# Two-layer GRU plus MoE kernel: ordering of the tensor engine's recurrent matmuls at a chunk's first step

A Trainium2 kernel in raw Bass, reviewed for correctness before it was run.

## The reference

~~~python
import numpy as np
import jax
import jax.numpy as jnp
def _softmax(x, axis=-1):
    return jax.nn.softmax(x, axis=axis)
def _gelu(x):
    return jax.nn.gelu(x, approximate=True)
def _silu(x):
    return jax.nn.silu(x)
def _sigmoid(x):
    return jax.nn.sigmoid(x)
def _layernorm(x, axis=-1, eps=1e-05):
    m = jnp.mean(x, axis=axis, keepdims=True)
    v = jnp.var(x, axis=axis, keepdims=True)
    return (x - m) / jnp.sqrt(v + eps)
def _scatter_add(tgt, idx, src, axis=0):
    return tgt.at[idx].add(src)
def _segment_sum(src, seg, n):
    return jax.ops.segment_sum(src, seg, n)
kernel_name = 'mk_cond_resid_d2_seqx_r4_e79b26'
def setup_inputs(seed: int=0):
    np.random.seed(seed)
    _w = jnp.asarray
    def _rec_inputs():
        import jax
        import jax.numpy as jnp
        _rk = jax.random.key(seed)
        x = -0.0003929 + 0.9999 * jax.random.normal(jax.random.fold_in(_rk, 1), (2, 1024, 256), jnp.float32)
        _lenS = 1024 - jax.random.randint(jax.random.fold_in(_rk, 7), (2,), 0, max(1, 1024 // 4) + 1, jnp.int32)
        _lenS2 = 1024 - jax.random.randint(jax.random.fold_in(_rk, 8), (2,), 0, max(1, 1024 // 4) + 1, jnp.int32)
        cond_1024 = 0.00513981 + 1.0024 * jax.random.normal(jax.random.fold_in(_rk, 11), (2, 256), jnp.float32)
        return (x, cond_1024)
    x, cond_1024 = _rec_inputs()
    def _L0_cond_setup():
        import jax, jax.numpy as jnp
        import numpy as np
        EMBED = 256
        HID = 256
        B, T = (32, 128)
        def _gru_layer(x, Wih, Whh, bih, bhh):
            H = Whh.shape[1]
            xg = jnp.einsum('bti,gi->tbg', x, Wih) + bih
            def step(h, xt):
                hg = h @ Whh.T + bhh
                xr, xz, xn = jnp.split(xt, 3, axis=-1)
                hr, hz, hn = jnp.split(hg, 3, axis=-1)
                r = jax.nn.sigmoid(xr + hr)
                z = jax.nn.sigmoid(xz + hz)
                n = jnp.tanh(xn + r * hn)
                h_new = (1.0 - z) * n + z * h
                return (h_new, h_new)
            h0 = jnp.zeros((x.shape[0], H), dtype=x.dtype)
            _, ys = jax.lax.scan(step, h0, xg)
            return jnp.transpose(ys, (1, 0, 2))
        key = jax.random.key(seed)
        ks = jax.random.split(key, 16)
        s_in = 1.0 / np.sqrt(EMBED)
        s_h = 1.0 / np.sqrt(HID)
        return {'x': jax.random.normal(ks[0], (B, T, EMBED), jnp.float32), 'context': jax.random.normal(ks[1], (B, HID), jnp.float32), 'W_in': jax.random.uniform(ks[2], (HID, EMBED), jnp.float32, -s_in, s_in), 'b_in': jax.random.uniform(ks[3], (HID,), jnp.float32, -s_in, s_in), 'Wih0': jax.random.uniform(ks[4], (3 * HID, HID), jnp.float32, -s_h, s_h), 'Whh0': jax.random.uniform(ks[5], (3 * HID, HID), jnp.float32, -s_h, s_h), 'bih0': jax.random.uniform(ks[6], (3 * HID,), jnp.float32, -s_h, s_h), 'bhh0': jax.random.uniform(ks[7], (3 * HID,), jnp.float32, -s_h, s_h), 'Wih1': jax.random.uniform(ks[8], (3 * HID, HID), jnp.float32, -s_h, s_h), 'Whh1': jax.random.uniform(ks[9], (3 * HID, HID), jnp.float32, -s_h, s_h), 'bih1': jax.random.uniform(ks[10], (3 * HID,), jnp.float32, -s_h, s_h), 'bhh1': jax.random.uniform(ks[11], (3 * HID,), jnp.float32, -s_h, s_h), 'W_out': jax.random.uniform(ks[12], (EMBED, HID), jnp.float32, -s_h, s_h), 'b_out': jax.random.uniform(ks[13], (EMBED,), jnp.float32, -s_h, s_h), 'W_gate': jax.random.uniform(ks[14], (HID, HID), jnp.float32, -s_h, s_h), 'b_gate': jax.random.uniform(ks[15], (HID,), jnp.float32, -s_h, s_h)}
    _L0_cond_all = _L0_cond_setup()
    _L0_cond_in = {k: v for k, v in _L0_cond_all.items() if k in ('W_in', 'b_in', 'Wih0', 'Whh0', 'bih0', 'bhh0', 'Wih1', 'Whh1', 'bih1', 'bhh1', 'W_out', 'b_out', 'W_gate', 'b_gate')}
    del _L0_cond_all
    def _L1_cond_setup():
        import jax, jax.numpy as jnp
        import numpy as np
        D, HS, HE, E, K = (256, 512, 256, 8, 2)
        B, T = (4, 256)
        N_SHARED = 1
        key = jax.random.key(seed)
        ks = jax.random.split(key, 9)
        g = lambda k, shape, s: jax.random.normal(k, shape, jnp.float32) * s
        return {'x': g(ks[0], (B, T, D), 1.0), 't_emb': g(ks[1], (B, D), 1.0), 'router_W': g(ks[2], (2 * D, E), 0.01), 'router_bias': jnp.zeros((E,), jnp.float32), 'w1': g(ks[3], (D, HS), 0.02), 'w3': g(ks[4], (D, HS), 0.02), 'w2': g(ks[5], (HS, D), 0.02), 'W1e': g(ks[6], (E, D, HE), 0.02), 'W2e': g(ks[7], (E, HE, D), 0.02)}
    _L1_cond_all = _L1_cond_setup()
    _L1_cond_in = {k: v for k, v in _L1_cond_all.items() if k in ('router_W', 'router_bias', 'w1', 'w3', 'w2', 'W1e', 'W2e')}
    del _L1_cond_all
    return {'x': x, 'cond_1024': cond_1024, 'L0_cond_W_in': _L0_cond_in['W_in'], 'L0_cond_b_in': _L0_cond_in['b_in'], 'L0_cond_Wih0': _L0_cond_in['Wih0'], 'L0_cond_Whh0': _L0_cond_in['Whh0'], 'L0_cond_bih0': _L0_cond_in['bih0'], 'L0_cond_bhh0': _L0_cond_in['bhh0'], 'L0_cond_Wih1': _L0_cond_in['Wih1'], 'L0_cond_Whh1': _L0_cond_in['Whh1'], 'L0_cond_bih1': _L0_cond_in['bih1'], 'L0_cond_bhh1': _L0_cond_in['bhh1'], 'L0_cond_W_out': _L0_cond_in['W_out'], 'L0_cond_b_out': _L0_cond_in['b_out'], 'L0_cond_W_gate': _L0_cond_in['W_gate'], 'L0_cond_b_gate': _L0_cond_in['b_gate'], 'L1_cond_router_W': _L1_cond_in['router_W'], 'L1_cond_router_bias': _L1_cond_in['router_bias'], 'L1_cond_w1': _L1_cond_in['w1'], 'L1_cond_w3': _L1_cond_in['w3'], 'L1_cond_w2': _L1_cond_in['w2'], 'L1_cond_W1e': _L1_cond_in['W1e'], 'L1_cond_W2e': _L1_cond_in['W2e']}
def reference(x, cond_1024, L0_cond_W_in, L0_cond_b_in, L0_cond_Wih0, L0_cond_Whh0, L0_cond_bih0, L0_cond_bhh0, L0_cond_Wih1, L0_cond_Whh1, L0_cond_bih1, L0_cond_bhh1, L0_cond_W_out, L0_cond_b_out, L0_cond_W_gate, L0_cond_b_gate, L1_cond_router_W, L1_cond_router_bias, L1_cond_w1, L1_cond_w3, L1_cond_w2, L1_cond_W1e, L1_cond_W2e):
    import jax
    import jax.numpy as jnp
    def _L0_cond_ref(x, context, W_in, b_in, Wih0, Whh0, bih0, bhh0, Wih1, Whh1, bih1, bhh1, W_out, b_out, W_gate, b_gate):
        import jax, jax.numpy as jnp
        import numpy as np
        EMBED = 256
        HID = 256
        B, T = (32, 128)
        def _gru_layer(x, Wih, Whh, bih, bhh):
            H = Whh.shape[1]
            xg = jnp.einsum('bti,gi->tbg', x, Wih) + bih
            def step(h, xt):
                hg = h @ Whh.T + bhh
                xr, xz, xn = jnp.split(xt, 3, axis=-1)
                hr, hz, hn = jnp.split(hg, 3, axis=-1)
                r = jax.nn.sigmoid(xr + hr)
                z = jax.nn.sigmoid(xz + hz)
                n = jnp.tanh(xn + r * hn)
                h_new = (1.0 - z) * n + z * h
                return (h_new, h_new)
            h0 = jnp.zeros((x.shape[0], H), dtype=x.dtype)
            _, ys = jax.lax.scan(step, h0, xg)
            return jnp.transpose(ys, (1, 0, 2))
        ctx = context[:, None, :]
        mixed = jnp.tanh(jnp.einsum('bte,he->bth', x, W_in) + b_in + ctx)
        h1 = _gru_layer(mixed, Wih0, Whh0, bih0, bhh0)
        h2 = _gru_layer(h1, Wih1, Whh1, bih1, bhh1)
        gate = jax.nn.sigmoid(jnp.einsum('bh,gh->bg', context, W_gate) + b_gate)
        gated = gate[:, None, :] * h2 + h2
        return jnp.einsum('bth,eh->bte', gated, W_out) + b_out
    def _L1_cond_ref(x, t_emb, router_W, router_bias, w1, w3, w2, W1e, W2e):
        import jax, jax.numpy as jnp
        import numpy as np
        D, HS, HE, E, K = (256, 512, 256, 8, 2)
        B, T = (4, 256)
        N_SHARED = 1
        Bb, Tt, C = x.shape
        xf = x.reshape(-1, C)
        tf = jnp.broadcast_to(t_emb[:, None, :], (Bb, Tt, C)).reshape(-1, C)
        N = xf.shape[0]
        shared = jax.nn.silu(xf @ w1) * (xf @ w3) @ w2
        s = jax.nn.sigmoid((jnp.concatenate([xf, tf], axis=-1) @ router_W).astype(jnp.float32))
        sel_scores = s + router_bias
        _, topk_idx = jax.lax.top_k(sel_scores, K)
        s_sel = jnp.take_along_axis(s, topk_idx, axis=1)
        denom = s_sel.sum(axis=1, keepdims=True)
        gates = jnp.where(denom > 1e-09, s_sel / (denom + 1e-09), 1.0 / K).astype(x.dtype)
        combine = jnp.zeros((N, E), x.dtype).at[jnp.arange(N)[:, None], topk_idx].add(gates)
        h = jax.nn.gelu(jnp.einsum('nc,ech->enh', xf, W1e), approximate=False)
        y = jnp.einsum('enh,ehc->enc', h, W2e)
        routed = jnp.einsum('ne,enc->nc', combine, y)
        return ((shared + routed) / (N_SHARED + K)).reshape(Bb, Tt, C)
    x = x + _L0_cond_ref(x, cond_1024, L0_cond_W_in, L0_cond_b_in, L0_cond_Wih0, L0_cond_Whh0, L0_cond_bih0, L0_cond_bhh0, L0_cond_Wih1, L0_cond_Whh1, L0_cond_bih1, L0_cond_bhh1, L0_cond_W_out, L0_cond_b_out, L0_cond_W_gate, L0_cond_b_gate)
    x = x + _L1_cond_ref(x, cond_1024, L1_cond_router_W, L1_cond_router_bias, L1_cond_w1, L1_cond_w3, L1_cond_w2, L1_cond_W1e, L1_cond_W2e)
    return x
_drawn_inputs = setup_inputs
def setup_inputs(seed=0):
    import zlib
    import numpy as np
    out = dict(_drawn_inputs(seed))
    spreads = {'L1_cond_router_bias': (0.0, 0.587)}
    factors = {'L0_cond_b_in': 8.0,
     'L0_cond_bih0': 3.219,
     'L0_cond_bhh0': 8.0,
     'L0_cond_bhh1': 3.757,
     'L0_cond_W_gate': 3.904,
     'L0_cond_b_gate': 60.505,
     'L1_cond_router_W': 8.0,
     'L1_cond_w1': 7.059,
     'L1_cond_w3': 6.929,
     'L1_cond_w2': 6.919,
     'L1_cond_W1e': 4.468,
     'L1_cond_W2e': 4.341}
    for name, (base, spread) in spreads.items():
        noise = np.random.default_rng([zlib.crc32(name.encode()), seed]).standard_normal(out[name].shape)
        drawn = base * np.exp(spread * noise) if base else spread * noise
        out[name] = jnp.asarray(drawn.astype(out[name].dtype))
    for name, factor in factors.items():
        out[name] = (out[name] * factor).astype(out[name].dtype)
    return out
~~~

## The kernel before

This version failed with a data race:

~~~text
PsumBankConflict: PSUM bank conflict (core 0): DVE READ(bank0) and the earlier PE WRITE(bank0) both use PSUM bank 0, partitions 0-31, and nothing orders them: the earlier instruction is PE instruction #33 and engine DVE is only synchronized with PE instructions through #28. Two engines may not access one 2048-byte PSUM bank within the same 32-partition quadrant at the same time, reads included and whether or not their bytes overlap (here partitions 0-31 on PE and 0-127 on DVE): the bank is one single-ported RAM per partition and the hardware does not arbitrate. On trn2 the NEFF runs to completion and NRT reports TRAINIUM_NC_ERROR_TYPE_PSUM_COLLISION (NRT_EXEC_COMPLETED_WITH_ERR, code 1004), a colliding read can return corrupted data and a colliding Activation or DVE write is mostly dropped; measured for every pairing of a PE write, an Activation read or write and a DVE read or write in one block, clean across quadrants and across banks. Order the two with a semaphore wait, or put them on different banks. (neuron-cc's scheduler fences such pairs, in a pass concourse does not run; Tile serializes the accesses to each PSUM bank.)
Prior Instruction I-185 :  PE Matmult out=[dt.float32@bank0_set:[[512, 32], [1, 192]]] in=[dt.float32@w_h0_set+768:[[1536, 128], [1, 192]], dt.float32@slots0_set+3:[[2176, 128], [4, 32]]] start_tensor_calc=False stop_tensor_calc=False tile_size=(128, 32) tile_position=(0, 0) 
[cut]
~~~

~~~python
from contextlib import ExitStack
import concourse.bass as bass
from concourse import mybir
from concourse.alu_op_type import AluOpType as ALU
ACT = mybir.ActivationFunctionType
AX = mybir.AxisListType
F32 = mybir.dt.float32
P = 128
B, T, D = 2, 1024, 256
KT = D // P
NQ = 4
U = D // NQ
UB = U // 32
NGATE = 4
CH = 16
ROWS = CH * B
BODY = 2 * CH
NBODY = T // BODY
LAG = CH + 4
PITCH = ROWS * 4
DIAG = PITCH + B * 4
HS, E, HE = 512, 8, 256
TB = 512
NTB = B * T // TB
SH, EX = HS // P, E * HE // P
class Order:
    def __init__(self, names):
        self.value = {n: i + 1 for i, n in enumerate(names)}
    def at(self, name):
        return self.value[name]
DVE_STEP = ("r_t", "hnz_t", "pre_n", "zh", "h")
ACT_STEP = ("r", "z", "omz", "n")
def dve_at(j, what):
    return len(DVE_STEP) * j + DVE_STEP.index(what) + 1
def act_at(j, what):
    return len(ACT_STEP) * j + ACT_STEP.index(what) + 1
def gru_moe_kernel(nc, a, out):
    with ExitStack() as ctx:
        def sb(name, *shape):
            return ctx.enter_context(nc.sbuf_tensor(name, list(shape), F32))
        def sem(name):
            return ctx.enter_context(nc.semaphore(name))
        w_in = sb("w_in", P, KT, D)
        w_x = [sb(f"w_x{l}", P, KT, NQ, 3 * U) for l in range(2)]
        w_h = [sb(f"w_h{l}", P, KT, NQ, 3 * U) for l in range(2)]
        w_b = [sb(f"w_b{l}", P, NQ, NGATE * U) for l in range(2)]
        w_out = sb("w_out", P, KT, D)
        w_gate = sb("w_gate", P, KT, D)
        w_r = sb("w_r", P, 2 * KT, E)
        w_1 = sb("w_1", P, KT, HS)
        w_3 = sb("w_3", P, KT, HS)
        w_2 = sb("w_2", P, SH, D)
        w_1e = sb("w_1e", P, E, KT, HE)
        w_2e = sb("w_2e", P, E, KT, D)
        b_in = sb("b_in", P, KT)
        b_out = sb("b_out", P, KT)
        b_gate = sb("b_gate", P, KT)
        b_r = sb("b_r", E, 1)
        cond = sb("cond", P, KT, B)
        ones = sb("ones", P, ROWS)
        x_t = sb("x_t", P, KT, T * B)
        mixed = sb("mixed", P, KT, T * B + ROWS)
        hist = sb("hist", P, KT, ROWS + T * B)
        in_bias = sb("in_bias", P, KT, B)
        gate1 = sb("gate1", P, KT, B)
        stage = [sb(f"stage{l}", P, KT, ROWS) for l in range(2)]
        slots = [sb(f"slots{l}", P, CH * DIAG) for l in range(2)]
        r_pre = [sb(f"r_pre{l}", P, ROWS, UB) for l in range(2)]
        hnz = [[sb(f"hnz{l}_{p}", P, 2, ROWS, UB, 2) for p in range(2)] for l in range(2)]
        f_r = [sb(f"f_r{l}", P, B * UB, 2) for l in range(2)]
        v_n = [sb(f"v_n{l}", P, B * UB, 2) for l in range(2)]
        f_z = [sb(f"f_z{l}", P, B * UB, 2) for l in range(2)]
        t_h = [sb(f"t_h{l}", P, B * UB, 2) for l in range(2)]
        z_s = [sb(f"z_s{l}", P, B * UB) for l in range(2)]
        banks = [ctx.enter_context(nc.psum_tensor(f"bank{i}", [P, TB], F32)) for i in range(8)]
        gates = [[banks[2 * l + p] for p in range(2)] for l in range(2)]
        s_ld = sem("s_ld")
        s_ld2 = sem("s_ld2")
        s_set = sem("s_set")
        s_bias = sem("s_bias")
        s_pick = sem("s_pick")
        s_tail = sem("s_tail")
        s_mps = sem("s_mps")
        s_mix = sem("s_mix")
        s_stg = sem("s_stg")
        s_x0 = sem("s_x0")
        s_hist = sem("s_hist")
        KINDS = ("pe", "dve", "act", "pool", "x", "xn", "go")
        sets = [[{k: sem(f"s_{k}{l}_{p}") for k in KINDS} for p in range(2)] for l in range(2)]
        def set_range(l, p):
            nums = [s.num for s in sets[l][p].values()]
            assert nums == list(range(nums[0], nums[0] + len(nums)))
            return range(nums[0], nums[0] + len(nums))
        c_pe, c_act, c_dve, c_out, c_go = (sem(f"c_{n}") for n in ("pe", "act", "dve", "out", "go"))
        assert [c.num for c in (c_pe, c_act, c_dve, c_out)] == list(range(c_pe.num, c_pe.num + 4))
        first_loads = [(w_in, "w_in"), (b_in, "b_in"), (cond, "cond"), (x_t, "x_t"),
                       (w_x[0], "w_x0"), (w_h[0], "w_h0"), (w_x[1], "w_x1"), (w_h[1], "w_h1")]
        late_loads = [(w_out, "w_out"), (w_gate, "w_gate"), (w_r, "w_r"), (w_1, "w_1"), (w_3, "w_3"), (w_2, "w_2"),
                      (w_1e, "w_1e"), (w_2e, "w_2e"), (b_out, "b_out"), (b_gate, "b_gate"), (b_r, "b_r")]
        NSET = 5 + 2 * 5
        def slot_state(l, j):
            return slots[l][:, j * DIAG:j * DIAG + B * 4].rearrange("p (c e) -> p c e", e=2)
        def slot_tile(l, j, kt):
            at = j * PITCH + kt * 2 + 1
            return slots[l][:, at:at + (ROWS - 1) * 4 + 1:4]
        def schedule(s0, n):
            for s in range(s0, s0 + n):
                yield s, (s if s < T else None), (s - LAG if 0 <= s - LAG < T else None)
        def project(pe, l, p, piece, last=None):
            ps = gates[l][p]
            for g in range(NQ):
                rows = ps[32 * g:32 * g + 32, :]
                if piece == 0:
                    mm = pe.matmul(rows[:, 0:NGATE * U], ones[:, :], w_b[l][:, g, :], start=True, stop=False,
                                   tile_position=(0, 32 * g), skip_group_check=True)
                else:
                    mm = pe.matmul(rows[:, U:NGATE * U], stage[l][:, piece - 1, :], w_x[l][:, piece - 1, g, :],
                                   start=False, stop=False, tile_position=(0, 32 * g), skip_group_check=True)
            if last is not None:
                mm.then_inc(last, 1)
        def recur(pe, l, t):
            p, j = t // CH % 2, t % CH
            s = sets[l][p]
            if j == 0 and t >= CH:
                pe.wait_ge(sets[l][1 - p]["go"], 1)
            if j:
                pe.wait_ge(s["dve"], dve_at(j - 1, "h"))
            elif t >= CH:
                pe.wait_ge(sets[l][1 - p]["dve"], dve_at(CH - 1, "h"))
            for kt in range(KT):
                for g in range(NQ):
                    mm = pe.matmul(gates[l][p][32 * g:32 * g + 32, 0:3 * U], slot_tile(l, j, kt), w_h[l][:, kt, g, :],
                                   start=False, stop=False, tile_position=(0, 32 * g), skip_group_check=True)
            mm.then_inc(s["pe"], 1)
        def pe_slots(pe, s0, n):
            for s, t0, t1 in schedule(s0, n):
                c, j = divmod(s, CH)
                p = c % 2
                if t0 is not None:
                    recur(pe, 0, t0)
                elif j == 0:
                    pe.wait_ge(sets[0][1 - p]["go"], 1)
                if s >= CH and j < 3:
                    if j == 0:
                        pe.wait_ge(sets[0][p]["pool"], 1)
                    project(pe, 1, 1 - p, j, sets[1][p]["x"] if j == 2 else None)
                if t0 is not None and j in (6, 8, 10):
                    if j == 6:
                        pe.wait_ge(sets[0][p]["pool"], 2)
                    project(pe, 0, 1 - p, (j - 6) // 2, sets[0][p]["x"] if j == 10 else None)
                if t1 is not None:
                    recur(pe, 1, t1)
        def blocks(ap):
            return ap.rearrange("p (b i) -> p b i", i=32)
        def turn_xn(v, l, p):
            v.transpose(hnz[l][p][:, 0, :, :, 1].rearrange("p i b -> p b i"), blocks(gates[l][p][:, 3 * U:4 * U]))\
                .then_inc(sets[l][1 - p]["xn"], 1)
        def dve_head(v, l, t):
            p, j = t // CH % 2, t % CH
            s = sets[l][p]
            if j == 0:
                if t >= CH:
                    v.wait_ge(sets[l][1 - p]["go"], 1)
                v.wait_ge(sets[l][1 - p]["xn"], 1)
            v.wait_ge(s["pe"], j + 1)
            v.transpose(r_pre[l][:].rearrange("p i b -> p b i"), blocks(gates[l][p][:, 2 * U:3 * U])).then_inc(s["dve"], 1)
        def dve_pre(v, l, t):
            p, j = t // CH % 2, t % CH
            s = sets[l][p]
            v.transpose(hnz[l][p][:].rearrange("p g i b e -> p e g b i")[:, 0],
                        gates[l][p][:, 0:2 * U].rearrange("p (g b i) -> p g b i", g=2, i=32)).then_inc(s["dve"], 1)
            v.wait_ge(s["dve"], dve_at(j, "hnz_t"))
            v.wait_ge(s["act"], act_at(j, "r"))
            pairs = hnz[l][p][:, 0, B * j:B * j + B].rearrange("p i b e -> p (i b e)")
            v.tensor_tensor_scan(flat(v_n[l]), flat(f_r[l]), pairs, 0.0, ALU.mult, ALU.add).then_inc(s["dve"], 1)
        def flat(t):
            return t[:].rearrange("p c e -> p (c e)")
        def dve_zh(v, l, t):
            p, j = t // CH % 2, t % CH
            s = sets[l][p]
            v.wait_ge(s["act"], act_at(j, "z"))
            v.tensor_tensor(t_h[l][:, :, 1], z_s[l][:], slot_state(l, j)[:, :, 1], ALU.mult).then_inc(s["dve"], 1)
        def dve_h(v, l, t):
            p, j = t // CH % 2, t % CH
            s = sets[l][p]
            v.wait_ge(s["dve"], dve_at(j, "zh"))
            if j == 0:
                v.wait_ge(s["pool"], 1)
            v.wait_ge(s["act"], act_at(j, "n"))
            v.tensor_tensor_scan(slot_state(l, (j + 1) % CH).rearrange("p c e -> p (c e)"), flat(f_z[l]), flat(t_h[l]),
                                 0.0, ALU.mult, ALU.add).then_inc(s["dve"], 1)
        def dve_slots(v, s0, n, tail=True):
            for s, t0, t1 in schedule(s0, n):
                c, j = divmod(s, CH)
                p = c % 2
                before = t1 - 1 if t1 else None if t1 == 0 or s < LAG else T - 1
                if t0 is not None:
                    dve_head(v, 0, t0)
                if before is not None:
                    dve_h(v, 1, before)
                if t0 is not None:
                    dve_pre(v, 0, t0)
                    dve_zh(v, 0, t0)
                    if j == 12:
                        v.wait_ge(sets[0][p]["x"], 1)
                        turn_xn(v, 0, 1 - p)
                if s >= CH and j == 3:
                    v.wait_ge(sets[1][p]["x"], 1)
                    turn_xn(v, 1, 1 - p)
                if t1 is not None:
                    dve_head(v, 1, t1)
                if t0 is not None:
                    dve_h(v, 0, t0)
                if t1 is not None:
                    dve_pre(v, 1, t1)
                    dve_zh(v, 1, t1)
        def act_step(act, l, t):
            p, j = t // CH % 2, t % CH
            s = sets[l][p]
            if j == 0 and t >= CH:
                act.wait_ge(sets[l][1 - p]["go"], 1)
            act.wait_ge(s["dve"], dve_at(j, "r_t"))
            own = r_pre[l][:, B * j:B * j + B, :].rearrange("p i b -> p (i b)")
            act.activation(f_r[l][:, :, 1], own, ACT.Sigmoid).then_inc(s["act"], 1)
            act.wait_ge(s["dve"], dve_at(j, "hnz_t"))
            own = hnz[l][p][:, 1, B * j:B * j + B, :, 0].rearrange("p i b -> p (i b)")
            act.activation(z_s[l][:], own, ACT.Sigmoid).then_inc(s["act"], 1)
            act.activation(f_z[l][:, :, 1], own, ACT.Sigmoid, scale=-1.0).then_inc(s["act"], 1)
            act.wait_ge(s["dve"], dve_at(j, "pre_n"))
            act.activation(t_h[l][:, :, 0], v_n[l][:, :, 1], ACT.Tanh).then_inc(s["act"], 1)
        def act_slots(act, s0, n):
            for s, t0, t1 in schedule(s0, n):
                if t0 is not None:
                    act_step(act, 0, t0)
                if t1 is not None:
                    act_step(act, 1, t1)
        def read_out(pool, l, dst, done):
            by = slots[l][:].rearrange("p (j r) -> p j r", r=DIAG)
            view = dst.rearrange("p k (j b) -> p k j b", b=B)
            for kt in range(KT):
                own = by[:, :, 0:B * 4].rearrange("p j (b k e) -> p j b k e", b=B, e=2)[:, :, :, kt, 1]
                pool.tensor_copy(view[:, kt, 0:CH - 1], own[:, 1:CH])
                last = pool.tensor_copy(view[:, kt, CH - 1], own[:, 0])
            last.then_inc(done, 1)
        def pool_slots(pool, s0, n, where):
            for s, t0, t1 in schedule(s0, n):
                c, j = divmod(s, CH)
                p = c % 2
                if j == 0:
                    if s >= CH:
                        pool.wait_ge(sets[0][1 - p]["go"], 1)
                        pool.wait_ge(sets[0][1 - p]["dve"], dve_at(CH - 1, "h"))
                    read_out(pool, 0, stage[1][:], sets[0][p]["pool"])
                    if t0 is not None:
                        pool.tensor_copy(stage[0][:], mixed[:, :, where(c + 1)]).then_inc(sets[0][p]["pool"], 1)
                if t1 is not None and t1 % CH == 0:
                    cb = t1 // CH
                    pb = cb % 2
                    if t1 >= CH:
                        pool.wait_ge(sets[1][1 - pb]["go"], 1)
                        pool.wait_ge(sets[1][1 - pb]["dve"], dve_at(CH - 1, "h"))
                    read_out(pool, 1, hist[:, :, where(cb)], sets[1][pb]["pool"])
        def sp_slots(sp, s0, n):
            for s, t0, t1 in schedule(s0, n):
                for l, t in ((0, t0), (1, t1)):
                    if t is not None and t % CH == 0:
                        p = t // CH % 2
                        now = sets[l][p]
                        for k in ("pe", "dve", "act"):
                            sp.wait_ge(now[k], 1)
                        sp.wait_ge(now["pool"], 2 - l)
                        sp.sem_clear(set_range(l, 1 - p))
                        sp.sem_inc(now["go"], 1)
        UNITS = [("s", u) for u in range(SH)] + [("e", u) for u in range(EX)]
        H_BANKS = [banks[i] for i in (2, 3, 4, 5)]
        ACC = [banks[0], banks[1]]
        C_BANKS = [banks[6], banks[7]]
        gated = sb("gated", P, KT, TB)
        x2 = sb("x2", P, KT, TB)
        y = sb("y", P, KT, TB)
        scores = sb("scores", 32, 2, TB)
        by_tok = sb("by_tok", 32, 2, TB // 32, 32)
        gt = sb("gt", 32, TB // 32, E, E)
        ge = sb("ge", 32, TB // 32, E, E)
        lower = sb("lower", 32, E, E)
        rank = sb("rank", 32, TB // 32, E)
        mask = sb("mask", 32, TB // 32, E)
        sel = sb("sel", 32, TB // 32, E)
        denom = sb("denom", 32, TB // 32)
        big = sb("big", 32, TB // 32)
        recip = sb("recip", 32, TB // 32)
        half = sb("half", 32, TB // 32)
        comb = sb("comb", 32, TB // 32, 32)
        comb_t = sb("comb_t", 32, TB)
        pick = sb("pick", 32, E, P)
        act_t = [sb(f"act_t{i}", P, TB) for i in range(2)]
        mid = [sb(f"mid{i}", P, TB) for i in range(2)]
        hid = [sb(f"hid{i}", P, TB) for i in range(3)]
        r_bias = sb("r_bias", E, B)
        gsig = sb("gsig", P, KT, B)
        pe_order = Order(["out0", "out1", "route"] + [("up", u) for u in range(SH + EX)][:2]
                         + sum([[("up", u), ("down", u - 2)] for u in range(2, SH + EX)], [])
                         + [("down", SH + EX - 2), ("down", SH + EX - 1)])
        act_order = Order(["score0", "score1"] + [("act", u) for u in range(SH + EX)])
        DVE_ROUTE = ["gated", "x20", "x21", "sel_s", "tok0", "tok1", "gt", "ge", "d", "dl", "rk", "rank", "mask", "sel",
                     "denom", "big", "dplus", "recip", "r_half", "half", "w_sel", "w_tie", "comb", "comb_t"]
        dve_names = ["gated", "x20", "x21"]
        for u in range(SH):
            dve_names += [("mid", u), ("hid", u)]
        dve_names += DVE_ROUTE[3:]
        for u in range(SH, SH + EX):
            dve_names += [("mid", u), ("hid", u)]
        dve_names += ["y0", "y1"]
        dve_order = Order(dve_names)
        block = ctx.enter_context(nc.Block())
        @block.sync
        def _(sp):
            for t, name in first_loads:
                sp.dma_start(t[:], a[name]).then_inc(s_ld, 16)
            for l in range(2):
                sp.wait_ge(s_set, NSET)
                sp.dma_start(w_b[l][0:1, :, U:NGATE * U], a[f"b_x{l}"]).then_inc(s_ld, 16)
                sp.dma_start(w_b[l][1:2, :, 0:3 * U], a[f"b_h{l}"]).then_inc(s_ld, 16)
            for t, name in late_loads:
                sp.dma_start(t[:], a[name]).then_inc(s_ld2, 16)
            sp_slots(sp, 0, BODY)
            with sp.Fori(1, NBODY):
                sp_slots(sp, BODY, BODY)
            with sp.Fori(0, NTB) as k:
                for i, (c, n) in enumerate(((c_pe, pe_order), (c_act, act_order), (c_dve, dve_order))):
                    sp.wait_ge(c, len(n.value))
                sp.dma_start(out[:, :, bass.ds(k * TB, TB)], y[:]).then_inc(c_out, 16)
                sp.wait_ge(c_out, 16)
                sp.sem_clear(range(c_pe.num, c_pe.num + 4))
                sp.sem_inc(c_go, 1)
        @block.tensor
        def _(pe):
            pe.wait_ge(s_ld, 16 * (len(first_loads) + 4))
            pe.wait_ge(s_set, NSET)
            for i in range(NTB * KT):
                nb, m = divmod(i, KT)
                if i >= 4:
                    pe.wait_ge(s_mix, B * (i - 3))
                for kt in range(KT):
                    mm = pe.matmul(banks[4 + i % 4][:], w_in[:, kt, m * P:(m + 1) * P], x_t[:, kt, nb * TB:(nb + 1) * TB],
                                   start=(kt == 0), stop=(kt == KT - 1))
                mm.then_inc(s_mps, 1)
            pe.wait_ge(s_stg, 1)
            for piece in range(3):
                project(pe, 0, 0, piece, s_x0 if piece == 2 else None)
            pe_slots(pe, 0, BODY)
            with pe.Fori(1, NBODY):
                pe_slots(pe, BODY, BODY)
            pe_slots(pe, T, LAG)
            pe.wait_ge(s_ld2, 16 * len(late_loads))
            pe.wait_ge(s_pick, 1)
            pe.wait_ge(s_hist, 1)
            for m in range(KT):
                for kt in range(KT):
                    pe.matmul(banks[4][:, B * m:B * m + B], w_gate[:, kt, m * P:(m + 1) * P], cond[:, kt, :],
                              start=(kt == 0), stop=(kt == KT - 1))
            for kt in range(KT):
                mm = pe.matmul(banks[5][0:E, 0:B], w_r[:, KT + kt, :], cond[:, kt, :], start=(kt == 0), stop=(kt == KT - 1))
            mm.then_inc(s_mps, 1)
            with pe.Fori(0, NTB) as k:
                pe.wait_ge(c_go, k + 1)
                pe.wait_ge(c_dve, dve_order.at("gated"))
                for m in range(KT):
                    for kt in range(KT):
                        mm = pe.matmul(H_BANKS[m][:], w_out[:, kt, m * P:(m + 1) * P], gated[:, kt, :],
                                       start=(kt == 0), stop=(kt == KT - 1))
                    mm.then_inc(c_pe, 1)
                pe.wait_ge(c_dve, dve_order.at("x21"))
                for kt in range(KT):
                    mm = pe.matmul(C_BANKS[0][0:E, :], w_r[:, kt, :], x2[:, kt, :], start=(kt == 0), stop=(kt == KT - 1))
                mm.then_inc(c_pe, 1)
                def up(u):
                    kind, i = UNITS[u]
                    if kind == "s":
                        if u >= 2:
                            pe.wait_ge(c_dve, dve_order.at(("hid", u - 2)))
                        for w, bank in ((w_1, H_BANKS[2 * (u % 2)]), (w_3, H_BANKS[2 * (u % 2) + 1])):
                            for kt in range(KT):
                                mm = pe.matmul(bank[:], w[:, kt, i * P:(i + 1) * P], x2[:, kt, :],
                                               start=(kt == 0), stop=(kt == KT - 1))
                    else:
                        e, m = divmod(i, KT)
                        if i == 0:
                            pe.wait_ge(c_dve, dve_order.at("comb_t"))
                        if i < 4:
                            pe.wait_ge(c_dve, dve_order.at(("hid", SH - 1)))
                        else:
                            pe.wait_ge(c_dve, dve_order.at(("hid", u - 3)))
                        if m == 0:
                            mm = pe.matmul(C_BANKS[e % 2][:], pick[:, e, :], comb_t[:], start=True, stop=True)
                        for kt in range(KT):
                            mm = pe.matmul(H_BANKS[i % 4][:], w_1e[:, e, kt, m * P:(m + 1) * P], x2[:, kt, :],
                                           start=(kt == 0), stop=(kt == KT - 1))
                    mm.then_inc(c_pe, 1)
                def down(u):
                    kind, i = UNITS[u]
                    pe.wait_ge(c_dve, dve_order.at(("hid", u)))
                    w = w_2[:, i, :] if kind == "s" else w_2e[:, i // KT, i % KT, :]
                    for m in range(KT):
                        mm = pe.matmul(ACC[m][:], w[:, m * P:(m + 1) * P], hid[u % 3][:],
                                       start=(u == 0), stop=(u == SH + EX - 1))
                    mm.then_inc(c_pe, 1)
                for u in range(SH + EX):
                    up(u)
                    if u >= 2:
                        down(u - 2)
                down(SH + EX - 2)
                down(SH + EX - 1)
        @block.vector
        def _(v):
            v.memset(ones[:], 1.0).then_inc(s_set, 1)
            v.memset(mixed[:, :, T * B:], 0.0).then_inc(s_set, 1)
            v.memset(pick[:], 0.0).then_inc(s_set, 1)
            v.memset(scores[:], 0.0).then_inc(s_set, 1)
            v.memset(comb[:], 0.0).then_inc(s_set, 1)
            for l in range(2):
                v.memset(w_b[l][:], 0.0).then_inc(s_set, 1)
                v.memset(slots[l][:], 0.0).then_inc(s_set, 1)
                v.memset(f_r[l][:], 0.0).then_inc(s_set, 1)
                v.memset(f_z[l][:], 0.0).then_inc(s_set, 1)
                v.memset(t_h[l][:], 0.0).then_inc(s_set, 1)
            v.wait_ge(s_ld, 16 * (len(first_loads) + 4))
            for b in range(B):
                last = v.tensor_tensor(in_bias[:, :, b], b_in[:], cond[:, :, b], ALU.add)
            last.then_inc(s_bias, 1)
            v.wait_ge(s_x0, 1)
            turn_xn(v, 0, 0)
            dve_slots(v, 0, BODY)
            with v.Fori(1, NBODY):
                dve_slots(v, BODY, BODY)
            dve_slots(v, T, LAG)
            dve_h(v, 1, T - 1)
            v.wait_ge(s_mix, B * NTB * KT + KT)
            v.tensor_scalar(gate1[:], gsig[:], 1.0, None, ALU.add).then_inc(s_tail, 1)
            for e in range(E):
                for o in range(E):
                    last = v.memset(lower[:, e, o:o + 1], 1.0 if o < e else 0.0)
            last.then_inc(s_tail, 1)
            v.wait_ge(s_tail, 2)
            v.wait_ge(s_hist, 1)
            def put(ins):
                return ins.then_inc(c_dve, 1)
            def after(name):
                v.wait_ge(c_dve, dve_order.at(name))
            with v.Fori(0, NTB) as k:
                v.wait_ge(c_go, k + 1)
                here = hist[:, :, bass.ds(k * TB + ROWS, TB)].rearrange("p k (t b) -> p k t b", b=B)
                for b in range(B):
                    for kt in range(KT):
                        last = v.tensor_scalar(gated[:, kt, b::B], here[:, kt, :, b], gate1[:, kt, b:b + 1], None, ALU.mult)
                put(last)
                for m in range(KT):
                    v.wait_ge(c_pe, pe_order.at(f"out{m}"))
                    put(v.scalar_tensor_tensor(x2[:, m, :], H_BANKS[m][:], b_out[:, m:m + 1],
                                               x_t[:, m, bass.ds(k * TB, TB)], ALU.add, ALU.add))
                def hidden(u):
                    kind, i = UNITS[u]
                    v.wait_ge(c_act, act_order.at(("act", u)))
                    if u >= 3:
                        v.wait_ge(c_pe, pe_order.at(("down", u - 3)))
                    if kind == "s":
                        one, two = H_BANKS[2 * (u % 2)], H_BANKS[2 * (u % 2) + 1]
                        put(v.tensor_tensor(mid[u % 2][:], act_t[u % 2][:], one[:], ALU.mult))
                    else:
                        two = C_BANKS[i // KT % 2]
                        put(v.scalar_tensor_tensor(mid[u % 2][:], act_t[u % 2][:], 1.0, H_BANKS[i % 4][:], ALU.add, ALU.mult))
                    after(("mid", u))
                    put(v.tensor_tensor(hid[u % 3][:], mid[u % 2][:], two[:], ALU.mult))
                for u in range(SH):
                    hidden(u)
                v.wait_ge(c_act, act_order.at("score1"))
                put(v.tensor_scalar(scores[0:E, 1, :], scores[0:E, 0, :], b_r[:, 0:1], None, ALU.add))
                put(v.transpose(by_tok[:, 0].rearrange("p n e -> p (n e)"), scores[:, 0, :]))
                after("sel_s")
                put(v.transpose(by_tok[:, 1].rearrange("p n e -> p (n e)"), scores[:, 1, :]))
                after("tok1")
                NT = TB // 32
                mine = by_tok[:, 1, :, 0:E].unsqueeze(3).to_broadcast([32, NT, E, E])
                other = by_tok[:, 1, :, 0:E].unsqueeze(2).to_broadcast([32, NT, E, E])
                put(v.tensor_tensor(gt[:], other, mine, ALU.is_gt))
                put(v.tensor_tensor(ge[:], other, mine, ALU.is_ge))
                after("ge")
                put(v.tensor_tensor(ge[:], ge[:], gt[:], ALU.subtract))
                after("d")
                put(v.tensor_tensor(ge[:], ge[:], lower[:].unsqueeze(1).to_broadcast([32, NT, E, E]), ALU.mult))
                after("dl")
                put(v.tensor_tensor(gt[:], gt[:], ge[:], ALU.add))
                after("rk")
                put(v.tensor_reduce(rank[:], gt[:], AX.X, ALU.add))
                after("rank")
                put(v.tensor_scalar(mask[:], rank[:], 1.5, None, ALU.is_lt))
                after("mask")
                put(v.tensor_tensor(sel[:], mask[:], by_tok[:, 0, :, 0:E], ALU.mult))
                after("sel")
                put(v.tensor_reduce(denom[:], sel[:], AX.X, ALU.add))
                after("denom")
                put(v.tensor_scalar(big[:], denom[:], 1e-9, None, ALU.is_gt))
                put(v.tensor_scalar(recip[:], denom[:], 1e-9, None, ALU.add))
                after("dplus")
                put(v.reciprocal(recip[:], recip[:]))
                after("recip")
                put(v.scalar_tensor_tensor(recip[:], recip[:], 0.5, big[:], ALU.mult, ALU.mult))
                put(v.tensor_scalar(half[:], big[:], -0.25, 0.25, ALU.mult, ALU.add))
                after("half")
                put(v.tensor_tensor(sel[:], sel[:], recip[:].unsqueeze(2).to_broadcast([32, NT, E]), ALU.mult))
                put(v.tensor_tensor(mask[:], mask[:], half[:].unsqueeze(2).to_broadcast([32, NT, E]), ALU.mult))
                after("w_tie")
                put(v.tensor_tensor(comb[:, :, 0:E], sel[:], mask[:], ALU.add))
                after("comb")
                put(v.transpose(comb_t[:], comb[:].rearrange("p n e -> p (n e)")))
                for u in range(SH, SH + EX):
                    hidden(u)
                v.wait_ge(c_pe, pe_order.at(("down", SH + EX - 1)))
                for m in range(KT):
                    put(v.scalar_tensor_tensor(y[:, m, :], ACC[m][:], 1.0 / 3.0, x2[:, m, :], ALU.mult, ALU.add))
        @block.scalar
        def _(act):
            act.wait_ge(s_bias, 1)
            for i in range(NTB * KT):
                nb, m = divmod(i, KT)
                act.wait_ge(s_mps, i + 1)
                for b in range(B):
                    act.activation(mixed[:, m, nb * TB + b:(nb + 1) * TB:B], banks[4 + i % 4][:, b::B], ACT.Tanh,
                                   bias=in_bias[:, m, b:b + 1]).then_inc(s_mix, 1)
            act_slots(act, 0, BODY)
            with act.Fori(1, NBODY):
                act_slots(act, BODY, BODY)
            act_slots(act, T, LAG)
            act.wait_ge(s_mps, NTB * KT + 1)
            for m in range(KT):
                act.activation(gsig[:, m, :], banks[4][:, B * m:B * m + B], ACT.Sigmoid, bias=b_gate[:, m:m + 1])\
                   .then_inc(s_mix, 1)
            act.activation(r_bias[:], banks[5][0:E, 0:B], ACT.Identity).then_inc(s_mix, 1)
            act.wait_ge(s_mix, B * NTB * KT + KT + 1)
            with act.Fori(0, NTB) as k:
                act.wait_ge(c_go, k + 1)
                act.wait_ge(c_pe, pe_order.at("route"))
                for b in range(B):
                    act.activation(scores[0:E, 0, b::B], C_BANKS[0][0:E, b::B], ACT.Sigmoid, bias=r_bias[:, b:b + 1])\
                       .then_inc(c_act, 1)
                for u in range(SH + EX):
                    kind, i = UNITS[u]
                    act.wait_ge(c_pe, pe_order.at(("up", u)))
                    if u >= 2:
                        act.wait_ge(c_dve, dve_order.at(("mid", u - 2)))
                    if kind == "s":
                        act.activation(act_t[u % 2][:], H_BANKS[2 * (u % 2)][:], ACT.Sigmoid).then_inc(c_act, 1)
                    else:
                        act.activation(act_t[u % 2][:], H_BANKS[i % 4][:], ACT.Erf, scale=0.5 ** 0.5).then_inc(c_act, 1)
        @block.gpsimd
        def _(pool):
            pool.wait_ge(s_set, NSET)
            pool.affine_select(out=pick[:], in_=pick[:], compare_op=ALU.not_equal, fill=1.0, base=0,
                               pattern=[[-1, E], [0, P]], channel_multiplier=1).then_inc(s_pick, 1)
            pool.wait_ge(s_mix, B * KT)
            pool.tensor_copy(stage[0][:], mixed[:, :, 0:ROWS]).then_inc(s_stg, 1)
            pool.wait_ge(s_x0, 1)
            pool.wait_ge(s_mix, B * NTB * KT)
            pool_slots(pool, 0, BODY, lambda c: bass.ds(c * ROWS, ROWS))
            with pool.Fori(1, NBODY) as k:
                pool_slots(pool, BODY, BODY, lambda c: bass.ds(k * (BODY * B) + (c * ROWS - BODY * B), ROWS))
            pool_slots(pool, T, LAG, lambda c: bass.ds(c * ROWS, ROWS))
            pool.wait_ge(sets[1][1]["dve"], dve_at(CH - 1, "h"))
            read_out(pool, 1, hist[:, :, T * B:], s_hist)
def _gate_columns(w, order):
    import numpy as np
    g = w.reshape((3, NQ, U) + w.shape[1:])
    g = np.stack([g[i] for i in order], axis=1)
    return np.moveaxis(g.reshape((NQ, 3 * U) + w.shape[1:]), (0, 1), (-2, -1))
def _state_rows(w):
    return w.reshape((NQ, UB, 32) + w.shape[1:]).swapaxes(1, 2).reshape((P, KT) + w.shape[1:])
def _rows(w):
    return w.reshape((-1, P) + w.shape[1:]).swapaxes(0, 1)
def kernel(**inputs):
    import numpy as np
    import concourse.bacc as bacc
    from concourse.bass_utils import run_bass_kernel_spmd
    i = {k: np.asarray(v) for k, v in inputs.items()}
    R, Z, N = 0, 1, 2
    tok = lambda v: v.transpose(2, 1, 0).reshape(D, T * B)
    arrays = {
        "x_t": _rows(tok(i["x"])), "cond": _rows(i["cond_1024"].T),
        "w_in": _rows(i["L0_cond_W_in"].T), "b_in": _rows(i["L0_cond_b_in"]),
        "w_out": _state_rows(i["L0_cond_W_out"].T), "b_out": _rows(i["L0_cond_b_out"]),
        "w_gate": _rows(_state_rows(i["L0_cond_W_gate"]).swapaxes(0, 1).reshape(D, D).T),
        "b_gate": _state_rows(i["L0_cond_b_gate"]),
        "w_r": _rows(i["L1_cond_router_W"]), "b_r": i["L1_cond_router_bias"].reshape(E, 1),
        "w_1": _rows(i["L1_cond_w1"]), "w_3": _rows(i["L1_cond_w3"]), "w_2": _rows(i["L1_cond_w2"]),
        "w_1e": i["L1_cond_W1e"].reshape(E, KT, P, HE).transpose(2, 0, 1, 3),
        "w_2e": i["L1_cond_W2e"].reshape(E, KT, P, D).transpose(2, 0, 1, 3),
    }
    for l in range(2):
        rows = _state_rows if l else _rows
        arrays[f"w_x{l}"] = rows(_gate_columns(i[f"L0_cond_Wih{l}"], (Z, R, N)))
        arrays[f"w_h{l}"] = _state_rows(_gate_columns(i[f"L0_cond_Whh{l}"], (N, Z, R)))
        arrays[f"b_x{l}"] = _gate_columns(i[f"L0_cond_bih{l}"], (Z, R, N))[None]
        arrays[f"b_h{l}"] = _gate_columns(i[f"L0_cond_bhh{l}"], (N, Z, R))[None]
    arrays = {k: np.ascontiguousarray(v) for k, v in arrays.items()}
    nc = bacc.Bacc("TRN2", target_bir_lowering=False, num_devices=1)
    a = {k: nc.dram_tensor(f"in_{k}", v.shape, F32, kind="ExternalInput").ap() for k, v in arrays.items()}
    out = nc.dram_tensor("out_y", (P, KT, T * B), F32, kind="ExternalOutput").ap()
    gru_moe_kernel(nc, a, out)
    r = run_bass_kernel_spmd(nc, [{f"in_{k}": v for k, v in arrays.items()}], core_ids=[0])
    y = r.results[0]["out_y"]
    return y.reshape(P, KT, T, B).transpose(3, 2, 1, 0).reshape(B, T, D)
~~~

## The change

The kernel runs a pipelined two-layer GRU with hand-written semaphores, then a mixture-of-experts block. Each 16-step chunk's input projection is put in a PSUM bank ahead of time, and VectorE transposes the n-gate columns out of it in `turn_xn`. The change makes the tensor engine wait for that transpose, through `xn` of the other parity's set, before the chunk's first recurrent matmul writes the same bank. This removes the bank conflict seen at step 0 and leaves the rest of the schedule alone.

~~~diff
--- before.py
+++ after.py
@@ -122,8 +122,10 @@
             p, j = t // CH % 2, t % CH
             s = sets[l][p]
             if j == 0 and t >= CH:
                 pe.wait_ge(sets[l][1 - p]["go"], 1)
+            if j == 0:
+                pe.wait_ge(sets[l][1 - p]["xn"], 1)
             if j:
                 pe.wait_ge(s["dve"], dve_at(j - 1, "h"))
             elif t >= CH:
                 pe.wait_ge(sets[l][1 - p]["dve"], dve_at(CH - 1, "h"))
~~~

## The check

The check is the build for the chip, then a run in the instruction-level simulator with its race detector on. The run must end, and the outputs must be finite and agree with the reference within bounds. The ways it can end:

A. it passes
B. a data race: two accesses to the same memory (SBUF, PSUM or DRAM) that nothing orders, a PSUM bank conflict among them
C. a semaphore race: a wait that different increments can meet, or an increment or clear that is not ordered with a wait and can change what the wait sees
D. deadlock or hang: instructions wait on each other for ever, whether the build finds the cycle, the simulator stops, or the run times out
E. NaN or inf turns up in an output or on the way
F. wrong values: finite, but they differ from the reference by more than the check allows
G. a read of memory that was never written or still holds another tile's data, or an access out of bounds
H. the build refuses the kernel: no space, an operand or instruction that the hardware rules do not allow, or a check of the builder such as low-precision accumulation
I. the chip stops the program with an error

## The review, before the run

**The reported conflict.** `turn_xn(v, 0, 0)` reads bank 0 after `s_x0`, and `recur(pe, 0, 0)` wrote bank 0 with no wait. The PSUM page of the Trainium skill says two engines may not touch one bank and quadrant together, even at different columns. `turn_xn` increments `sets[l][1 - p]["xn"]`, the semaphore PE now awaits. Layer 1's step 0 (slot 20) is likewise covered by the transpose in slot 19. Later chunks were already ordered by `dve_at(CH - 1, "h")`.

**The new wait itself.** There is one `xn` increment per set between clears. SP clears `set_range(l, 1 - p)` only after `now["pe"]` and `now["dve"]` reach 1, and PE passes its `xn` wait before that `pe` increment. DVE's transpose, with what stands before it on DVE, needs only PE work ahead of PE's `xn` wait (its `x` comes from slot 10 for 12, 2 for 3), so no cycle arises.

**Other banks.** `project` rewrites a bank only after PE has waited for the last `h` of that bank's previous chunk. In the recurrence, PE's step j+1 waits on `h` of step j, which follows both transposes. Banks 4 to 7 in the mixing phase are guarded by `s_mix >= B * (i - 3)`. Safe in these two phases, the recurrence and the mixing.

**SBUF reuse in the recurrence.**
- `r_pre`, `hnz`, `f_r`, `z_s`, `f_z`, `t_h` and `v_n` each have a count wait between last reader and next writer.
- `slot_tile(j)` meets only slot j's state: another slot j' would need m = 34j' − 32j + b, outside 0..31 for j' ≠ j.
- `stage` and `read_out` are guarded by `pool`, `dve` and `s_x0`.
- The memsets cover every element read before it is written.

**Layouts and numerics.** Gate columns (hn, z, r, xn), the bias rows and the state rows agree. The scans give r·hn + xn and (1−z)·n + z·h. All fp32.

**Semaphore counts at the end of the recurrence.** This is the first bad place. The tail is `pe_slots(pe, T, LAG)` with LAG = 20, so slots 1024 to 1043. Two of them have j = 0: 1024 and 1040.
- Slot 1024: c = 64, p = 0. PE takes `elif j == 0: pe.wait_ge(sets[0][1 - p]["go"], 1)` on `sets[0][1]["go"]`, which SP raised at t = 1008. Fine.
- Slot 1040: c = 65, p = 1. PE waits for `sets[0][0]["go"]`. SP raised it at t = 992, but at t = 1008 SP ran `sp.sem_clear(set_range(l, 1 - p))` on set 0, and KINDS includes `go`. PE could pass slot 1024 only after that clear.
- SP's chunk code ends with `sp.Fori(1, NBODY)`, at slot 1023, so nothing raises this `go` again.
- GpSimd waits on the same `go` at slot 1040, and on `sets[0][0]["dve"]` reaching 80, which no layer-0 step will supply.

PE therefore stops before `recur(1, 1020)`. DVE and ACT starve on `pe` and `dve`, and SP sits on `c_pe`.

**The output loop.** A second, independent cycle. PE, DVE and ACT each begin trip k with `wait_ge(c_go, k + 1)`, which at k = 0 needs 1. The only increment is `sp.sem_inc(c_go, 1)`, at the end of SP's own trip, after SP has waited for `c_pe`, `c_act` and `c_dve` to reach their full counts. Nothing primes `c_go`, so trip 0 cannot start. The wait should be for k.

**Could something else fail first?** The earlier run stopped at PE instruction 33, so all later code is unproven. Tracing slots 0 to 1039 found no unordered pair and no clear racing a wait. The build had already succeeded and the change adds only a wait. Output values are never reached.

Least trust: the tail slots' `go` waits and the unprimed `c_go`.

A 1%, B 4%, C 3%, D 88%, E 1%, F 1%, G 1%, H 1%, I 0%.

Forecast: D.

## The result

The version deadlocked.

~~~text
DeadlockException: Deadlock detected!
simulate(): machine quiescent with 19 timeline(s) still parked — deadlock:
  core 0 I-133: parked on SemWait { wait: SyncWait { sync_type: semaphore, id: 139, ant_name: Some("c_pe"), wait_mode: sem_ge_imm, wait_value: Some(43), wait_reg: None }, receive_overhead_ns: 0 }
  core 0 I-1422: parked on SemWait { wait: SyncWait { sync_type: semaphore, id: 117, ant_name: Some("s_go0_0"), wait_mode: sem_ge_imm, wait_value: Some(1), wait_reg: None }, receive_overhead_ns: 12 }
  core 0 I-3065: parked on SemWait { wait: SyncWait { sync_type: semaphore, id: 132, ant_name: Some("s_pe1_1"), wait_mode: sem_ge_imm, wait_value: Some(13), wait_reg: None }, receive_overhead_ns: 7 }
  core 0 I-3066: parked on DeviceAcquire { device: Engine { engine: DVE, component: WAIT_STAGE }, role: OTHER, parts: DeviceParts { mask: 65535, mode: 0 } }
  core 0 I-3068: parked on DeviceAcquire { device: Engine { engine: DVE, component: WAIT_STAGE }, role: OTHER, parts: DeviceParts { mask: 65535, mode: 0 } }
  core 0 I-4278: parked on SemWait { wait: SyncWait { sync_type: semaphore, id: 133, ant_name: Some("s_dve1_1"), wait_mode: sem_ge_imm, wait_value: Some(61), wait_reg: None }, receive_overhead_ns: 8 }
  core 0 I-4280: parked on DeviceAcquire { device: Engine { engine: Activation, component: WAIT_STAGE }, role: OTHER, parts: DeviceParts { mask: 65535, mode: 0 } }
  core 0 I-4281: parked on DeviceAcquire { device: Engine { engine: Activation, component: WAIT_STAGE }, role: OTHER, parts: DeviceParts { mask: 65535, mode: 0 } }
  core 0 I-4283: parked on DeviceAcquire { device: Engine { engine: Activation, component: WAIT_STAGE }, role: OTHER, parts: DeviceParts { mask: 65535, mode: 0 } }
  core 0 I-4285: parked on DeviceAcquire { device: Engine { engine: Activation, component: WAIT_STAGE }, role: OTHER, parts: DeviceParts { mask: 65535, mode: 0 } }
  core 0 I-4287: parked on DeviceAcquire { device: Engine { engine: Activation, component: WAIT_STAGE }, role: OTHER, parts: DeviceParts { mask: 65535, mode: 0 } }
  core 0 I-4288: parked on DeviceAcquire { device: Engine { engine: Activation, component: WAIT_STAGE }, role: OTHER, parts: DeviceParts { mask: 65535, mode: 0 } }
  core 0 I-4290: parked on DeviceAcquire { device: Engine { engine: Activation, component: WAIT_STAGE }, role: OTHER, parts: DeviceParts { mask: 65535, mode: 0 } }
  core 0 I-4292: parked on DeviceAcquire { device: Engine { engine: Activation, component: WAIT_STAGE }, role: OTHER, parts: DeviceParts { mask: 65535, mode: 0 } }
[cut]
~~~

## The repair

A later version passed the same check. Against the failing version:

~~~diff
--- before.py
+++ after.py
@@ -121,8 +121,8 @@
         def recur(pe, l, t):
             p, j = t // CH % 2, t % CH
             s = sets[l][p]
-            if j == 0 and t >= CH:
-                pe.wait_ge(sets[l][1 - p]["go"], 1)
+            if j == CH - 1 and t < T - 1:
+                pe.wait_ge(s["go"], 1)
             if j == 0:
                 pe.wait_ge(sets[l][1 - p]["xn"], 1)
             if j:
@@ -140,9 +140,7 @@
                 p = c % 2
                 if t0 is not None:
                     recur(pe, 0, t0)
-                elif j == 0:
-                    pe.wait_ge(sets[0][1 - p]["go"], 1)
-                if s >= CH and j < 3:
+                if CH <= s < T + CH and j < 3:
                     if j == 0:
                         pe.wait_ge(sets[0][p]["pool"], 1)
                     project(pe, 1, 1 - p, j, sets[1][p]["x"] if j == 2 else None)
@@ -161,9 +159,9 @@
             p, j = t // CH % 2, t % CH
             s = sets[l][p]
             if j == 0:
-                if t >= CH:
-                    v.wait_ge(sets[l][1 - p]["go"], 1)
                 v.wait_ge(sets[l][1 - p]["xn"], 1)
+            if j == CH - 1 and t < T - 1:
+                v.wait_ge(s["go"], 1)
             v.wait_ge(s["pe"], j + 1)
             v.transpose(r_pre[l][:].rearrange("p i b -> p b i"), blocks(gates[l][p][:, 2 * U:3 * U])).then_inc(s["dve"], 1)
         def dve_pre(v, l, t):
@@ -206,7 +204,7 @@
                     if j == 12:
                         v.wait_ge(sets[0][p]["x"], 1)
                         turn_xn(v, 0, 1 - p)
-                if s >= CH and j == 3:
+                if CH <= s < T + CH and j == 3:
                     v.wait_ge(sets[1][p]["x"], 1)
                     turn_xn(v, 1, 1 - p)
                 if t1 is not None:
@@ -219,8 +217,8 @@
         def act_step(act, l, t):
             p, j = t // CH % 2, t % CH
             s = sets[l][p]
-            if j == 0 and t >= CH:
-                act.wait_ge(sets[l][1 - p]["go"], 1)
+            if j == CH - 1 and t < T - 1:
+                act.wait_ge(s["go"], 1)
             act.wait_ge(s["dve"], dve_at(j, "r_t"))
             own = r_pre[l][:, B * j:B * j + B, :].rearrange("p i b -> p (i b)")
             act.activation(f_r[l][:, :, 1], own, ACT.Sigmoid).then_inc(s["act"], 1)
@@ -248,7 +246,7 @@
             for s, t0, t1 in schedule(s0, n):
                 c, j = divmod(s, CH)
                 p = c % 2
-                if j == 0:
+                if j == 0 and s <= T:
                     if s >= CH:
                         pool.wait_ge(sets[0][1 - p]["go"], 1)
                         pool.wait_ge(sets[0][1 - p]["dve"], dve_at(CH - 1, "h"))
@@ -291,7 +289,7 @@
         denom = sb("denom", 32, TB // 32)
         big = sb("big", 32, TB // 32)
         recip = sb("recip", 32, TB // 32)
-        half = sb("half", 32, TB // 32)
+        tie = sb("tie", 32, TB // 32)
         comb = sb("comb", 32, TB // 32, 32)
         comb_t = sb("comb_t", 32, TB)
         pick = sb("pick", 32, E, P)
@@ -305,13 +303,12 @@
                          + [("down", SH + EX - 2), ("down", SH + EX - 1)])
         act_order = Order(["score0", "score1"] + [("act", u) for u in range(SH + EX)])
         DVE_ROUTE = ["gated", "x20", "x21", "sel_s", "tok0", "tok1", "gt", "ge", "d", "dl", "rk", "rank", "mask", "sel",
-                     "denom", "big", "dplus", "recip", "r_half", "half", "w_sel", "w_tie", "comb", "comb_t"]
+                     "denom", "big", "dplus", "recip", "r_big", "tie", "w_sel", "w_tie", "comb", "comb_t"]
         dve_names = ["gated", "x20", "x21"]
         for u in range(SH):
             dve_names += [("mid", u), ("hid", u)]
         dve_names += DVE_ROUTE[3:]
-        for u in range(SH, SH + EX):
-            dve_names += [("mid", u), ("hid", u)]
+        dve_names += [("hid", u) for u in range(SH, SH + EX)]
         dve_names += ["y0", "y1"]
         dve_order = Order(dve_names)
         block = ctx.enter_context(nc.Block())
@@ -365,7 +362,6 @@
                 mm = pe.matmul(banks[5][0:E, 0:B], w_r[:, KT + kt, :], cond[:, kt, :], start=(kt == 0), stop=(kt == KT - 1))
             mm.then_inc(s_mps, 1)
             with pe.Fori(0, NTB) as k:
-                pe.wait_ge(c_go, k + 1)
                 pe.wait_ge(c_dve, dve_order.at("gated"))
                 for m in range(KT):
                     for kt in range(KT):
@@ -413,6 +409,7 @@
                         down(u - 2)
                 down(SH + EX - 2)
                 down(SH + EX - 1)
+                pe.wait_ge(c_go, k + 1)
         @block.vector
         def _(v):
             v.memset(ones[:], 1.0).then_inc(s_set, 1)
@@ -437,7 +434,7 @@
                 dve_slots(v, BODY, BODY)
             dve_slots(v, T, LAG)
             dve_h(v, 1, T - 1)
-            v.wait_ge(s_mix, B * NTB * KT + KT)
+            v.wait_ge(s_mix, B * NTB * KT + KT + 1)
             v.tensor_scalar(gate1[:], gsig[:], 1.0, None, ALU.add).then_inc(s_tail, 1)
             for e in range(E):
                 for o in range(E):
@@ -450,7 +447,6 @@
             def after(name):
                 v.wait_ge(c_dve, dve_order.at(name))
             with v.Fori(0, NTB) as k:
-                v.wait_ge(c_go, k + 1)
                 here = hist[:, :, bass.ds(k * TB + ROWS, TB)].rearrange("p k (t b) -> p k t b", b=B)
                 for b in range(B):
                     for kt in range(KT):
@@ -469,8 +465,8 @@
                         one, two = H_BANKS[2 * (u % 2)], H_BANKS[2 * (u % 2) + 1]
                         put(v.tensor_tensor(mid[u % 2][:], act_t[u % 2][:], one[:], ALU.mult))
                     else:
-                        two = C_BANKS[i // KT % 2]
-                        put(v.scalar_tensor_tensor(mid[u % 2][:], act_t[u % 2][:], 1.0, H_BANKS[i % 4][:], ALU.add, ALU.mult))
+                        put(v.tensor_tensor(hid[u % 3][:], act_t[u % 2][:], C_BANKS[i // KT % 2][:], ALU.mult))
+                        return
                     after(("mid", u))
                     put(v.tensor_tensor(hid[u % 3][:], mid[u % 2][:], two[:], ALU.mult))
                 for u in range(SH):
@@ -506,11 +502,11 @@
                 after("dplus")
                 put(v.reciprocal(recip[:], recip[:]))
                 after("recip")
-                put(v.scalar_tensor_tensor(recip[:], recip[:], 0.5, big[:], ALU.mult, ALU.mult))
-                put(v.tensor_scalar(half[:], big[:], -0.25, 0.25, ALU.mult, ALU.add))
-                after("half")
+                put(v.tensor_tensor(recip[:], recip[:], big[:], ALU.mult))
+                put(v.tensor_scalar(tie[:], big[:], -0.5, 0.5, ALU.mult, ALU.add))
+                after("tie")
                 put(v.tensor_tensor(sel[:], sel[:], recip[:].unsqueeze(2).to_broadcast([32, NT, E]), ALU.mult))
-                put(v.tensor_tensor(mask[:], mask[:], half[:].unsqueeze(2).to_broadcast([32, NT, E]), ALU.mult))
+                put(v.tensor_tensor(mask[:], mask[:], tie[:].unsqueeze(2).to_broadcast([32, NT, E]), ALU.mult))
                 after("w_tie")
                 put(v.tensor_tensor(comb[:, :, 0:E], sel[:], mask[:], ALU.add))
                 after("comb")
@@ -520,6 +516,7 @@
                 v.wait_ge(c_pe, pe_order.at(("down", SH + EX - 1)))
                 for m in range(KT):
                     put(v.scalar_tensor_tensor(y[:, m, :], ACC[m][:], 1.0 / 3.0, x2[:, m, :], ALU.mult, ALU.add))
+                v.wait_ge(c_go, k + 1)
         @block.scalar
         def _(act):
             act.wait_ge(s_bias, 1)
@@ -540,7 +537,6 @@
             act.activation(r_bias[:], banks[5][0:E, 0:B], ACT.Identity).then_inc(s_mix, 1)
             act.wait_ge(s_mix, B * NTB * KT + KT + 1)
             with act.Fori(0, NTB) as k:
-                act.wait_ge(c_go, k + 1)
                 act.wait_ge(c_pe, pe_order.at("route"))
                 for b in range(B):
                     act.activation(scores[0:E, 0, b::B], C_BANKS[0][0:E, b::B], ACT.Sigmoid, bias=r_bias[:, b:b + 1])\
@@ -549,11 +545,12 @@
                     kind, i = UNITS[u]
                     act.wait_ge(c_pe, pe_order.at(("up", u)))
                     if u >= 2:
-                        act.wait_ge(c_dve, dve_order.at(("mid", u - 2)))
+                        act.wait_ge(c_dve, dve_order.at(("mid" if u - 2 < SH else "hid", u - 2)))
                     if kind == "s":
                         act.activation(act_t[u % 2][:], H_BANKS[2 * (u % 2)][:], ACT.Sigmoid).then_inc(c_act, 1)
                     else:
-                        act.activation(act_t[u % 2][:], H_BANKS[i % 4][:], ACT.Erf, scale=0.5 ** 0.5).then_inc(c_act, 1)
+                        act.activation(act_t[u % 2][:], H_BANKS[i % 4][:], ACT.Gelu).then_inc(c_act, 1)
+                act.wait_ge(c_go, k + 1)
         @block.gpsimd
         def _(pool):
             pool.wait_ge(s_set, NSET)
~~~

## Which parts matter

Each of these was run through the same check:

- only the part of the repair at lines 124 to 167 (from `if j == 0 and t >= CH:`) of the failing version: deadlocked, as before
- only the part of the repair at lines 209 to 251 (from `if s >= CH and j == 3:`) of the failing version: deadlocked, as before
- only the part of the repair at lines 368 to 440 (from `pe.wait_ge(c_go, k + 1)`) of the failing version: deadlocked, as before
- only the part of the repair at lines 523 to 556 (from `@block.scalar`) of the failing version: deadlocked, as before
- the repair without its part at lines 124 to 167 (from `if j == 0 and t >= CH:`) of the failing version: deadlocked, as before
- the repair without its part at lines 209 to 251 (from `if s >= CH and j == 3:`) of the failing version: deadlocked, as before

## Why

**The fault.** The tail call `pe_slots(pe, T, LAG)` covers slots 1024 to 1043, with `T = 1024`, `CH = 16` and `LAG = CH + 4 = 20`. Layer 0 has no steps left there, so PE takes `elif j == 0: pe.wait_ge(sets[0][1 - p]["go"], 1)` at slots 1024 and 1040.

- Slot 1024 has c = 64 and p = 0. It waits for `s_go0_1`, which SP raised for the chunk at t = 1008.
- Slot 1040 has c = 65 and p = 1. It waits for `s_go0_0`. SP raised that at t = 992. At t = 1008 SP ran `sp.sem_clear(set_range(l, 1 - p))` on set 0, and `KINDS` includes `"go"`. SP's schedule ends at slot 1023, so nothing raises it again.

**How the message comes about.** In PE's program the slot 1040 wait stands before `recur(pe, 1, t1)` for t1 = 1020, and far before the output loop. The parked waits fit this:

- `s_go0_0` >= 1 is that wait. I-1422 is numbered between SP's and DVE's instructions, which fits PE; this is inferred.
- `s_pe1_1` >= 13 is `j + 1` with j = 12. In chunk 63, of parity 1, that is t = 1020.
- `s_dve1_1` >= 61 is `dve_at(12, "r_t")` = 5·12 + 1, ACT's wait in the same step.
- `c_pe` >= 43 is SP in its first output trip: 3 + 20 + 20 names in `pe_order`. SP comes after its last `go` raise in code order and can never return to it.

**More stalls behind the first.**

- GpSimd at slot 1040 waits for the same `go`, and then for `sets[0][0]["dve"]` to reach `dve_at(CH - 1, "h")` = 80. No layer 0 step can supply that. Its later `s_hist` readout gates PE and DVE.
- PE, DVE and ACT open output trip 0 with a wait for `c_go` >= 1. SP's `sp.sem_inc(c_go, 1)` stands after its waits for all three engines' full counts. Neither side can move.

**What the repair does.**

- Lines 124 to 167 delete the `elif` wait and bound the projection by `CH <= s < T + CH`. Alone this still deadlocked: GpSimd remains stuck, DVE at slot 1043 would wait for an `x` that the bounded projection no longer gives, and `c_go` is unprimed. The repair without it also deadlocked.
- Lines 209 to 251 stop GpSimd with `s <= T` and bound DVE's `turn_xn` in step with the projection. The repair without them deadlocked, and alone they were not enough, since PE's `elif` stays.
- The `c_go` waits move from the head to the end of the trip for PE, DVE and ACT. Parts 368 to 440 and 523 to 556 each deadlocked alone. DVE's head wait is deleted at line 453, which lies in neither part. The repair without either was not run, so the need for them rests on the code.

By the code, these lines cure the fault; they were not run together apart from the rest of the repair. They remove waits for layer 0 chunks that do not exist, and the trip-end wait still holds trip k + 1 behind SP's clear. The guard on set reuse is kept by the new `j == CH - 1` wait on the set's own `go`, except at layer 1's step T − 1 in the tail; layer 0's step 1023 runs as the loop body's t = 63, so it still waits. By the trace, that move is not what ends the deadlock; it was not run apart from the rest.

**No part in the deadlock.** The `half` to `tie` rename, the 0.5 scaling, `ACT.Gelu` for `ACT.Erf`, the dropped `mid` of the experts and `s_mix` + 1 do not bear on it. The `xn` wait that the change added stays in the repair. The change did not cause the deadlock: the waits that stall stand in the version before too, whose run stopped earlier at the bank conflict.

**Not settled.** It is not shown whether the maths edits or the `s_mix` edit were needed to pass. The repair also drops PE's satisfiable wait at slot 1024, but its new wait at layer 0's step 1023, the loop body's t = 63, is on the same `s_go0_1`. GpSimd's parked line is not among those printed.

## On a chip

It would hang on a chip: PE would wait for a semaphore that no remaining instruction raises, and `c_go` would block trip 0 even if the tail stalls were passed. This rests on the code and on the Trainium skill's "Debugging Trainium Hangs", which lists unsatisfiable semaphore waits as a cause of hangs. No chip run is shown.

## The review in hindsight

The forecast was right. One thing that supports it is that the review treated everything after the early conflict as unproven: "The earlier run stopped at PE instruction 33, so all later code is unproven."

What decided it was walking the tail slot by slot. That found two slots with j = 0 and separated the satisfiable wait at 1024 from the one at 1040, whose `go` SP had already cleared.

The prediction "PE therefore stops before `recur(1, 1020)`" matches the parked values 13 and 61, and "SP sits on `c_pe`" matches 43. GpSimd's stall at slot 1040 was also named; its parked line is not printed. The repair without lines 209 to 251 deadlocked, which fits, but DVE's unbounded wait for `x` at slot 1043 would also explain that run.

The `c_go` cycle was read correctly from the code, but the failing run stopped before it, so no output shows it directly. The suggested cure, waiting for k at the head of the trip, was not run; the repair waits for k + 1 at the end.

## What to carry to other kernels

When a fix clears an early failure, treat all code after that point as never run, and trace the drain slots past the last real step as well as the steady loop. For each wait there, name the instruction that raises the semaphore and check that no clear wipes that raise before the wait is met; if one does, check that the raising engine has not already left the loop that would raise it again. For a handshake at the head of a loop, put trip 0 into the wait value: if it is above zero, nothing primes the semaphore and the only increment comes after the waiters' own work, nothing starts. A repair of one such stall may leave others standing, as four partial repairs here did.
